# A change to a kernel

A Trainium2 kernel in raw Bass. Each change is traced through the code before it is run; then its result is given, and at the end why.

## The inputs

The reference program's inputs, by name, type and shape:

~~~text
L0_attn_x: float32 [16, 256, 128]
L0_attn_gamma_in: float32 [128]
L0_attn_Wq: float32 [128, 1024]
L0_attn_Wk: float32 [128, 1024]
L0_attn_Wv: float32 [128, 1024]
L0_attn_gnn_w: float32 [2, 64, 64]
L0_attn_gnn_b: float32 [2, 64]
L0_attn_lin_w: float32 [64, 64]
L0_attn_lin_b: float32 [64]
L0_attn_Wo: float32 [1024, 128]
L0_attn_gamma_out: float32 [128]
L0_ffn_norm_weight: float32 [128]
L0_ffn_router_weight: float32 [8, 128]
L0_ffn_gate_up_weight: float32 [8, 704, 128]
L0_ffn_down_weight: float32 [8, 128, 352]
L0_ffn_residual_alpha: float32 []
~~~

## The kernel

This version passes the check below. Parts that the changes do not touch are left out, as marked.

~~~python
from contextlib import ExitStack
import concourse.bass as bass
from concourse import mybir
P = 128
BATCHES, TOKENS, DIM = 16, 256, 128
HEADS, DHEAD = 16, 64
PAIRS = HEADS // 2
TILES = TOKENS // P
HD = HEADS * DHEAD
ALL = BATCHES * TOKENS
EXPERTS, HID = 8, 352
CHOICES = 2
SIDE = TILES * CHOICES
EARLY = BATCHES - 2
ROOM = BATCHES * TILES
FIRST = EARLY * SIDE - EXPERTS
STEPS = BATCHES * SIDE + EXPERTS - 1
DONE = EARLY * SIDE + EXPERTS - 1
BINS = 2 * EXPERTS
RING = 8
CHUNK = 4
CHUNKS_OUT = BATCHES * TILES // CHUNK
CHUNKS_DONE = EARLY * TILES // CHUNK
ROWS = ALL * CHOICES
ROW = DIM + 2
ID, SHARE = DIM, DIM + 1
CLEAR = 8
SLOT_ROWS = (EXPERTS * ROOM + EXPERTS) * P
CHUNKS = [(c, min(P, HID - c)) for c in range(0, HID, P)]
NC = len(CHUNKS)
EPS_LN, EPS_RMS = 1e-5, 1e-6
MASKED = -3.0e38
SCALE = DHEAD ** -0.5
f32, f32r, bf16, u32 = mybir.dt.float32, mybir.dt.float32r, mybir.dt.bfloat16, mybir.dt.uint32
ALU = mybir.AluOpType
ACT = mybir.ActivationFunctionType
X = mybir.AxisListType.X
assert SLOT_ROWS % (CLEAR * P) == 0 and RING % 2 == 0
class Signal:
    def __init__(self, sem, per):
        self.sem, self.per = sem, per
    def wait(self, engine, turn, k):
        engine.wait_ge(self.sem, turn * self.per + k)
def build_program(nc, x, wq, wk, wv, wvT, gnn_w, gnn_b, lin_wT, lin_b, wo, gamma_in, gamma_out,
                  norm_w, routerT, guT, downT, alpha, slots, pairs, out):
    ctx = ExitStack()
    attn = ExitStack()
    def sb(name, shape, dt=f32, where=ctx):
        return where.enter_context(nc.sbuf_tensor(name, shape, dt))
    def sem(name):
        return ctx.enter_context(nc.semaphore(name))
    with ctx:
        bank = [ctx.enter_context(nc.psum_tensor(f"bank{i}", [P, 512], f32)) for i in range(8)]
        x_all = sb("x_all", [P, BATCHES * TILES, DIM])
        y_now = sb("y_now", [P, TILES, DIM])
        ident = sb("ident", [P, P])
        half = sb("half", [P, TILES])
        gout = sb("gout", [P, DIM])
        normw = sb("normw", [P, 1])
        hold = sb("hold", [P, 2])
        warm = sb("warm", [P, 1])
        rtT = sb("rtT", [P, EXPERTS])
        alph = sb("alph", [P, 1])
        lb = sb("lb", [P, 1])
        gin = sb("gin", [P, 1])
        yb = sb("yb", [P, 1])
        yT = sb("yT", [P, TOKENS])
        zT = sb("zT", [P, TOKENS])
        st4 = sb("st4", [P, TILES, 6])
        mv4 = sb("mv4", [P, TILES, 2])
        ve4 = sb("ve4", [P, TILES])
        rs4 = sb("rs4", [P, TILES])
# ... lines 73 to 87 left out
        zero = sb("zero", [P, CLEAR * ROW])
# ... lines 89 to 104 left out
        done = sb("done", [P, EXPERTS])
# ... lines 106 to 120 left out
        gu_lo = sb("gu_lo", [P, EXPERTS, 2 * HID], f32r)
        gu_top = zin[:, :, :].rearrange("p r d -> p (r d)")[:, 0:2 * HID].bitcast(f32r)
# ... lines 123 to 127 left out
        maskf = at("maskf", [P, 2, 2, DHEAD], bf16)
        before_f = at("before_f", [P, P])
        w_hi = at("w_hi", [P, 2, HD], f32r)
        w_lo = at("w_lo", [P, 2, HD], f32r)
        v_hi = at("v_hi", [P, HD], f32r)
        v_lo = at("v_lo", [P, HD], f32r)
        vnat = at("vnat", [P, TILES, HD])
        ea = at("ea", [P, 3, 2, P])
        eb = at("eb", [P, 3, 2, 2 * P])
        deg = at("deg", [P, 3, 4, DHEAD])
        qk = at("qk", [P, 2, 2 * TOKENS])
        gt0 = at("gt0", [P, PAIRS, 2, TOKENS])
        gt1 = at("gt1", [P, PAIRS, 2, P])
        gvT = at("gvT", [P, PAIRS, TOKENS])
        vT = at("vT", [P, PAIRS, TOKENS])
        aT = at("aT", [P, PAIRS, TOKENS])
        f1T = at("f1T", [P, 4, TOKENS])
        g1 = at("g1", [P, 2, TILES, P])
        dT = at("dT", [P, TOKENS])
        z1 = at("z1", [P, 2, TOKENS])
        z2 = at("z2", [P, 2, TOKENS])
        f2T = at("f2T", [P, 4, TOKENS])
        wo_sb = at("wo_sb", [P, PAIRS, P])
        gw = at("gw", [P, 2, P])
        gb = at("gb", [P, 2])
        cy_hi = at("cy_hi", [P, P], f32r)
        cy_lo = at("cy_lo", [P, P], f32r)
        lwo = at("lwo", [P, PAIRS, P])
        pick = at("pick", [P, 2, P], bf16)
        mask = at("mask", [P, 2, TILES, DHEAD], bf16)
        idw = at("idw", [P, 2 * P])
        stat = at("stat", [P, TILES, 6])
        mv_ = at("mv_", [P, TILES, 2])
        ve = at("ve", [P, TILES])
        rstd = at("rstd", [P, TILES])
        xh = at("xh", [P, TILES, DIM])
        xn = at("xn", [P, TILES, DIM])
        xt_hi = at("xt_hi", [P, TOKENS], f32r)
        xt_lo = at("xt_lo", [P, TOKENS], f32r)
        nmax = at("nmax", [P, 3, 4])
        ssum = at("ssum", [P, 3, 4])
        den = at("den", [P, 3, 4])
        rs = at("rs", [P, 3, 4])
        wgt = at("wgt", [P, 3, 4])
        attn.close()
        raw_gu = sb("raw_gu", [P, 2, 2 * HID])
        dn = sb("dn", [P, EXPERTS, NC, DIM])
        gu_hi = sb("gu_hi", [P, EXPERTS, 2 * HID], f32r)
        ssg = sb("ssg", [P, 2, HID])
        shT = sb("shT", [P, 2, NC, P])
        zout = sb("zout", [P, RING, DIM])
        sz_hi = sb("sz_hi", [P, 2, P], f32r)
        sz_lo = sb("sz_lo", [P, 2, P], f32r)
        shid = sb("shid", [P, 2, NC * P])
        passed_by_bin = sb("passed_by_bin", [P, BINS, BINS])
        passed_bin = sb("passed_bin", [P, STEPS - FIRST, BINS])
        counted = sb("counted", [P, STEPS - FIRST, BINS])
        got = sb("got", [P, BATCHES * TILES, CHOICES, DIM])
        w_x0, w_x, w_small, w_fold = sem("w_x0"), sem("w_x"), sem("w_small"), sem("w_fold")
        w_gin, w_raw = sem("w_gin"), [sem(f"w_raw{i}") for i in range(3)]
        w_gu = [sem(f"w_gu{i}") for i in range(2)]
        w_dn = sem("w_dn")
        k_pads, k_half, k_ident, k_idw = sem("k_pads"), sem("k_half"), sem("k_ident"), sem("k_idw")
        k_consts, k_shape, k_dn0 = sem("k_consts"), sem("k_shape"), sem("k_dn0")
        k_high, k_low, k_vlow, k_casts = sem("k_high"), sem("k_low"), sem("k_vlow"), sem("k_casts")
        k_fold, k_kept, k_cy, k_alph = sem("k_fold"), sem("k_kept"), sem("k_cy"), sem("k_alph")
        d_ln = Signal(sem("d_ln"), 8)
        p_ln = Signal(sem("p_ln"), 2)
        s_xt = Signal(sem("s_xt"), 1)
        a_xt = Signal(sem("a_xt"), 1)
        d_xt = Signal(sem("d_xt"), 1)
        s_v = Signal(sem("s_v"), 4)
        a_v = Signal(sem("a_v"), 4)
        s_qk, a_qk = Signal(sem("s_qk"), PAIRS), Signal(sem("a_qk"), PAIRS)
        s_s = Signal(sem("s_s"), PAIRS)
        d_max = Signal(sem("d_max"), 2 * PAIRS)
        a_exp = Signal(sem("a_exp"), 2 * PAIRS)
        d_e = Signal(sem("d_e"), PAIRS)
        d_w = Signal(sem("d_w"), PAIRS)
        p_deg = Signal(sem("p_deg"), PAIRS)
        p_g = Signal(sem("p_g"), PAIRS)
        s_t, a_gt = Signal(sem("s_t"), PAIRS), Signal(sem("a_gt"), PAIRS)
        s_vt, a_vt = Signal(sem("s_vt"), 4), Signal(sem("a_vt"), 4)
        a_d = Signal(sem("a_d"), PAIRS)
        d_d = Signal(sem("d_d"), PAIRS)
        s_deg = Signal(sem("s_deg"), PAIRS)
        d_a = Signal(sem("d_a"), PAIRS)
        s_f1, d_z1 = Signal(sem("s_f1"), PAIRS), Signal(sem("d_z1"), PAIRS)
        a_f1 = Signal(sem("a_f1"), PAIRS)
        s_g1, a_g1 = Signal(sem("s_g1"), PAIRS), Signal(sem("a_g1"), PAIRS)
# ... lines 218 to 229 left out
        w_clear, d_tab, d_pre, d_zt = sem("w_clear"), sem("d_tab"), sem("d_pre"), sem("d_zt")
# ... lines 231 to 238 left out
        k_gu_top, k_gu_hi, k_gu_lo, w_out = sem("k_gu_top"), sem("k_gu_hi"), sem("k_gu_lo"), sem("w_out")
        def xt(t):
            return slice(t * P, (t + 1) * P)
# ... lines 242 to 246 left out
        NORMED = 14
        GAP, ONE_HOT = 3, 7
        TABLE_FIRST, TABLE_REST = 16, 38
        LOGITS, PLACES = slice(0, TILES * EXPERTS), slice(0, (SIDE + 1) * EXPERTS)
        AUX_Z, AUX_LOGITS, AUX_PLACES = slice(P, 3 * P), slice(3 * P, 3 * P + TILES * EXPERTS), \
            slice(3 * P + TILES * EXPERTS, 3 * P + TILES * EXPERTS + (SIDE + 1) * EXPERTS)
        SCORE_BANKS = (1, 2, 6)
        TURNED_BANKS = (4, 5, 3, 4)
        TILE_SCORES = (slice(0, P), slice(P, 3 * P))
        VALUE_BANKS = (3, 4, 5, 3)
        L1_BANK, L2_IN_BANK, L2_BANK = 0, 2, 1
        MIX, DEG = slice(0, TOKENS), slice(TOKENS, 2 * TOKENS)
        def score_bank(n, a):
            return bank[SCORE_BANKS[(2 * n + a) % 3]]
        def live(j):
            return 0 <= j < STEPS
        def used_before(j, slot):
            return (j - slot + RING - 1) // RING
        BY_POOL = (4, 5)
        block = ctx.enter_context(nc.Block())
        @block.sync
        def _(sp):
            xv = x.rearrange("(t p) d -> p t d", p=P)
            sp.dma_start(x_all[:, 0:TILES, :], xv[:, 0:TILES, :]).then_inc(w_x0, 16)
            sp.dma_start(raw[:, 0, :], wq).then_inc(w_raw[0], 16)
            sp.dma_start(raw[:, 1, :], wk).then_inc(w_raw[1], 16)
            sp.dma_start(gin[:, :], gamma_in).then_inc(w_gin, 16)
            sp.dma_start(raw[:, 2, :], wv).then_inc(w_raw[2], 16)
            sp.dma_start(wo_sb[:, :, :], wo.rearrange("(g p) d -> p g d", p=P)).then_inc(w_fold, 16)
            sp.dma_start(wvt[:, :, :], wvT.rearrange("(g p) d -> p g d", p=P)).then_inc(w_fold, 16)
            sp.wait_ge(k_pads, 1)
            for h in range(2):
                at_ = slice(h * DHEAD, (h + 1) * DHEAD)
                sp.dma_start(linT[at_, at_], lin_wT).then_inc(w_fold, 16)
                sp.dma_start(lb[at_, :], lin_b).then_inc(w_fold, 16)
            for h in range(2):
                at_ = slice(h * DHEAD, (h + 1) * DHEAD)
                for l in range(2):
                    sp.dma_start(gw[at_, l, at_], gnn_w[l]).then_inc(w_small, 16)
                    sp.dma_start(gb[at_, l:l + 1], gnn_b[l:l + 1, :].rearrange("o d -> d o")).then_inc(w_small, 16)
            for dst, src in ((normw[:, :], norm_w), (rtT[:, :], routerT),
                             (gout[:, :], gamma_out.to_broadcast([P, DIM])),
# ... lines 289 to 294 stand in the diff
                             zero[:, :]).then_inc(w_clear, 16)
            sp.wait_ge(k_low, 2)
            sp.wait_ge(k_vlow, 2)
            sp.wait_ge(k_casts, 2)
# ... lines 299 to 307 stand in the diff
                    sp.wait_ge(k_gu_lo, EXPERTS - 1 + e)
                else:
                    sp.wait_ge(k_gu_hi, e - 1)
                sp.dma_start(raw_gu[:, e % 2, :], guT[e]).then_inc(w_gu[e % 2], 16)
            ov = out.rearrange("(t p) d -> p t d", p=P)
            pv = pairs[0:ROWS, :].rearrange("(t p c) d -> p t c d", p=P, c=CHOICES)
            def fetch(k):
                t = slice(k * CHUNK, (k + 1) * CHUNK)
                sp.dma_start(got[:, t, :, :], pv[:, t, :, :]).then_inc(w_got[k], 16)
            def store(k):
                if k in BY_POOL:
                    sp.wait_ge(p_sum, BY_POOL.index(k) + 1)
                else:
                    sp.wait_ge(d_sum, sum(i not in BY_POOL for i in range(k)) + 1)
                t = slice(k * CHUNK, (k + 1) * CHUNK)
                sp.dma_start(ov[:, t, :], x_all[:, t, :]).then_inc(w_out, 16)
            def all_rows(j):
                for slot in range(RING):
                    sp.wait_ge(w_row[slot], 16 * used_before(j, slot))
            def load(j, row):
                if j >= RING:
                    sp.wait_ge(w_row[j % RING], 16 * (j // RING))
                sp.dma_start(zin[:, j % RING, :], slots[bass.ds(row, P), :]).then_inc(w_zin[j % RING], 16)
            load_reg = [sp.alloc_register(f"load_row{i}") for i in range(RING)]
            for j in range(STEPS):
                if j == 0:
                    sp.wait_ge(d_tab, TABLE_FIRST)
                if j == FIRST:
                    sp.wait_ge(d_tab, TABLE_REST)
                    z_free.wait(sp, BATCHES, 0)
                if j % RING == 0:
                    n = min(RING, STEPS - j)
                    sp.load(load_reg[:n], step_row[0:1, j:j + n])
                    rows = [sp.snap(r, min_val=0, max_val=SLOT_ROWS - P) for r in load_reg[:n]]
                load(j, rows[j % RING])
            all_rows(DONE)
            for k in range(CHUNKS_DONE):
                fetch(k)
            for k in range(2):
                store(k)
            all_rows(STEPS)
            for k in range(CHUNKS_DONE, CHUNKS_OUT):
                fetch(k)
            for k in range(2, CHUNKS_OUT):
                store(k)
            sp.wait_ge(w_out, 16 * CHUNKS_OUT)
        @block.gpsimd
        def _(pool):
# ... lines 356 to 371 left out
            def low_values():
                pool.wait_ge(k_high, 3)
                for h in range(2):
                    cols = slice(h * 512, (h + 1) * 512)
                    nc.gpsimd.tensor_tensor(v_lo[:, cols], raw[:, 2, cols], v_hi[:, cols].bitcast(f32),
                                            ALU.subtract).then_inc(k_vlow, 1)
            def late_constants():
                nc.gpsimd.memset(zero[:, :], 0.0)
# ... lines 380 to 395 left out
                nc.gpsimd.iota(zero[:, :].rearrange("p (r d) -> p r d", d=ROW)[:, :, ID].bitcast(u32),
                               pattern=[[1, CLEAR]], base=ROWS, channel_multiplier=CLEAR)
                nc.gpsimd.iota(ids[:, :, :], pattern=[[P * CHOICES, BATCHES * TILES], [1, CHOICES]], base=0,
                               channel_multiplier=CHOICES)
                for o, by, base in ((iot, 1, 0), (first_row, ROOM * P, 0), (next_row, ROOM * P, 0), (tile_from, P, 0),
                                    (tile_to, P, P), (step_no, 1, 0)):
                    last = nc.gpsimd.iota(o[:, :], pattern=[[by, o.shape[1]]], base=base, channel_multiplier=0,
                                          allow_small_or_imprecise_dtypes=True)
                last.then_inc(k_consts, 1)
            def deviation(b, step, d_step):
                d_ln.wait(pool, b, d_step)
                nc.gpsimd.tensor_tensor(rstd[:, :], ve[:, :], half[:, 0:TILES], ALU.pow).then_inc(p_ln.sem, 1)
            def graph(b, n):
                s = n % 3
                d_w.wait(pool, b, n + 1)
                nc.gpsimd.tensor_tensor(ea[:, s], ea[:, s],
                                        wgt[:, s, 0:2].unsqueeze(2).to_broadcast([P, 2, P]), ALU.mult)
                nc.gpsimd.tensor_tensor(eb[:, s], eb[:, s],
                                        wgt[:, s, 2:4].unsqueeze(2).to_broadcast([P, 2, 2 * P]),
                                        ALU.mult).then_inc(p_g.sem, 1)
            def degrees(b, n):
                s = n % 3
                if n >= 3:
                    s_deg.wait(pool, b, n - 2)
                nc.gpsimd.tensor_tensor(deg[:, s], den[:, s, :].unsqueeze(2).to_broadcast([P, 4, DHEAD]),
                                        rs[:, s, :].unsqueeze(2).to_broadcast([P, 4, DHEAD]),
                                        ALU.mult).then_inc(p_deg.sem, 1)
            def token_power(p, i):
                d_st.wait(pool, p, POWERS[i])
                nc.gpsimd.tensor_tensor(rs4[:, :], ve4[:, :], half[:, :], ALU.pow).then_inc(p_st.sem, 1)
            def scatter(p, c):
                nc.gpsimd.indirect_dma_start(slots, bass.IndirectOffsetOnAxis(ap=row_now[:, c:c + 1], axis=0),
                                             z4[:, c, :], None).then_inc(z_free.sem, 16)
            def rows_out(j):
                d_zout.wait(pool, j, 1)
                nc.gpsimd.indirect_dma_start(
                    pairs, bass.IndirectOffsetOnAxis(ap=zin[:, j % RING, ID:ID + 1].bitcast(u32), axis=0),
                    zout[:, j % RING, :], None, bounds_check=ROWS - 1, oob_is_err=False).then_inc(w_row[j % RING], 16)
            def total(k, n):
                t = slice(k * CHUNK, (k + 1) * CHUNK)
                pool.wait_ge(w_got[k], 16)
                nc.gpsimd.tensor_tensor(got[:, t, 0, :], got[:, t, 0, :], got[:, t, 1, :], ALU.add).then_inc(p_part, 1)
                pool.wait_ge(p_part, n + 1)
                nc.gpsimd.tensor_tensor(x_all[:, t, :], x_all[:, t, :], got[:, t, 0, :], ALU.add).then_inc(p_sum, 1)
                pool.wait_ge(p_sum, n + 1)
            def gate_up_low(e):
                pool.wait_ge(k_gu_top, e + 1)
# ... lines 443 to 471 stand in the diff
                if before is not None:
                    token_power(before, 0)
                degrees(b, 5)
# ... lines 475 to 489 stand in the diff
                if before is not None:
                    token_power(before, 1)
                if routed is not None:
# ... lines 493 to 498 stand in the diff
            deviation(0, 1, 7)
            low_values()
            late_constants()
            batch(0, None, None, 1)
            p_deg.wait(pool, 0, PAIRS)
            p_ln.wait(pool, 1, 2)
            pool.wait_ge(k_low, 2)
            pool.wait_ge(k_vlow, 2)
            pool.wait_ge(k_casts, 2)
            pool.wait_ge(k_fold, 3)
            nc.gpsimd.memset(dn[CHUNKS[-1][1]:P, :, NC - 1, :], 0.0).then_inc(k_dn0, 1)
            pool.wait_ge(k_dn0, 1)
            batch(1, 0, None, 2)
            pool.wait_ge(w_clear, 16 * (SLOT_ROWS // (CLEAR * P)))
            with pool.Fori(2, BATCHES - 1) as b:
                batch(b, b - 1, b - 2, b + 1)
            batch(BATCHES - 1, BATCHES - 2, BATCHES - 3, None)
            p, last = BATCHES - 2, BATCHES - 1
            for j in range(STEPS + 2):
                if j == 8:
                    d_pl.wait(pool, p, 5)
                    for c in range(SIDE):
                        scatter(p, c)
                if j == 9:
                    token_power(last, 0)
                if j == 14:
                    token_power(last, 1)
                if j == 18:
                    z_free.wait(pool, last, 0)
                    token_power(last, 2)
                if j == 29:
                    d_pl.wait(pool, last, 5)
                    for c in range(SIDE):
                        scatter(last, c)
                if live(j - 2):
                    rows_out(j - 2)
            d_st.wait(pool, last, 11)
            for n, k in enumerate(BY_POOL):
                total(k, n)
        @block.tensor
        def _(pe):
            def product(o, st, mo, first, last, **more):
                nc_mm = nc.tensor.matmul
                return nc_mm(o, st, mo, start=first, stop=last, **more)
            def product3(o, st_hi, st_lo, mo_hi, mo_lo, first=True, last=True, **more):
                product(o, st_hi, mo_lo, first, False, **more)
                product(o, st_lo, mo_hi, False, False, **more)
                return product(o, st_hi, mo_hi, False, last, **more)
            def folded_lin(part):
                if part == 0:
                    pe.wait_ge(w_fold, FOLD_ALL)
                else:
                    pe.wait_ge(k_kept, 1)
                for g in range(4 * part, 4 * part + 4):
# ... lines 553 to 568 left out
            def values(b, c, earlier):
# ... lines 570 to 581 left out
                cols = slice(h * 512, (h + 1) * 512)
                product3(bank[VALUE_BANKS[c]][:, :], xt_hi[:, xt(t)], xt_lo[:, xt(t)],
                         v_hi[:, cols], v_lo[:, cols]).then_inc(s_v.sem, 1)
            def queries_keys(b, n, earlier=None):
# ... lines 586 to 592 left out
                cols = slice(n * P, (n + 1) * P)
# ... lines 594 to 596 left out
            def scores(b, n, before=None, routed=None):
# ... lines 598 to 606 left out
                for h in range(2):
                    for a in range(2):
                        rows = slice(a * DHEAD, (a + 1) * DHEAD)
# ... lines 610 to 612 left out
                for t in range(TILES):
                    for a in range(2):
                        rows = slice(a * DHEAD, (a + 1) * DHEAD)
# ... lines 616 to 642 left out
            def mixed(o, left, n):
                for tile, moving, cols in ((0, gt0, slice(0, TOKENS)), (1, gt1, slice(P, TOKENS))):
                    for a in range(2):
                        rows = slice(a * DHEAD, (a + 1) * DHEAD)
# ... lines 647 to 850 left out
            def sorted_gate_up(j, e):
# ... lines 852 to 854 left out
                def half_of(w, part):
                    return w[:, bass.ds(e, 1), part * HID:(part + 1) * HID].rearrange("p o h -> p (o h)")
                for part in range(2):
                    mm = product3(bank[2 * part + j % 2][:, 0:HID], sz_hi[:, j % 2, :], sz_lo[:, j % 2, :],
                                  half_of(gu_hi, part), half_of(gu_lo, part))
# ... lines 860 to 896 left out
            def sorted_stage():
# ... lines 898 to 906 left out
                pe.wait_ge(k_gu_lo, EXPERTS)
# ... lines 908 to 931 left out
            pe.wait_ge(k_low, 2)
# ... lines 933 to 944 left out
        def _(act):
# ... lines 946 to 951 left out
            def folded_lin(part):
                act.wait_ge(k_fold, part + 1)
                copy(lwo[:, 4 * part:4 * part + 4, :],
# ... lines 955 to 962 left out
            def queries_keys(b, n):
                s_qk.wait(act, b, n + 1)
                copy(qk[:, n % 2, :], bank[0][:, :]).then_inc(a_qk.sem, 1)
            def exps(b, n, a):
                d_max.wait(act, b, 2 * n + 1 + a)
                if n >= 3 and a == 0:
                    s_t.wait(act, b, n - 2)
                s = n % 3
                for t, e in ((0, ea), (1, eb)):
                    i = 2 * t + a
                    done = nc.scalar.activation(e[:, s, a, :], score_bank(n, a)[:, TILE_SCORES[t]], ACT.Exp,
                                                bias=nmax[:, s, i:i + 1], accum_out=ssum[:, s, i:i + 1])
                done.then_inc(a_exp.sem, 1)
            def values_transposed(b, i):
                s_vt.wait(act, b, i + 1)
                copy(vT[:, 2 * i:2 * i + 2, :],
                     bank[TURNED_BANKS[i]][:, :].rearrange("p (n i) -> p n i", n=2)).then_inc(a_vt.sem, 1)
            def graph(b, n):
                s_t.wait(act, b, n + 1)
                copy(gt0[:, n, :, :], bank[3][:, :].rearrange("p (a i) -> p a i", a=2))
                copy(gt1[:, n, :, :], bank[4][:, 0:2 * P].rearrange("p (a i) -> p a i", a=2)).then_inc(a_gt.sem, 1)
            def mixed_values(b, n):
                d_a.wait(act, b, n + 1)
                copy(gvT[:, n, :], bank[5][:, MIX]).then_inc(a_d.sem, 1)
            def gelu1(b, n):
                if isinstance(b, int) and b == 0 and n == 0:
                    act.wait_ge(w_small, SMALL_ALL)
                d_z1.wait(act, b, n + 1)
                if n >= 4:
                    d_z2.wait(act, b, n - 3)
                nc.scalar.activation(f1T[:, n % 4, :], z1[:, n % 2, :], ACT.Gelu,
                                     bias=gb[:, 0:1]).then_inc(a_f1.sem, 1)
            def layer2_in(b, n):
                s_g1.wait(act, b, n + 1)
                if n >= 2:
                    s_h2.wait(act, b, n - 1)
                copy(g1[:, n % 2, :, :],
                     bank[L2_IN_BANK][:, 0:TOKENS].rearrange("p (t d) -> p t d", t=TILES)).then_inc(a_g1.sem, 1)
            def gelu2(b, n):
                d_z2.wait(act, b, n + 1)
                if n >= 4:
                    s_og.wait(act, b, n - 3)
                nc.scalar.activation(f2T[:, n % 4, :], z2[:, n % 2, :], ACT.Gelu,
                                     bias=gb[:, 1:2]).then_inc(a_f2.sem, 1)
            def gate_up_high(e):
                act.wait_ge(w_gu[e % 2], 16 * ((EXPERTS + e) // 2 + 1))
                if e == 0:
                    s_qk.wait(act, BATCHES - 1, PAIRS)
                copy(gu_hi[:, e, :], raw_gu[:, e % 2, :]).then_inc(k_gu_hi, 1)
            def batch(b, before, routed, after):
                exps(b, 0, 0)
                exps(b, 0, 1)
                values(b, 1)
                values(b, 2)
                values(b, 3)
                queries_keys(b, 2)
                values_transposed(b, 0)
                exps(b, 1, 0)
                exps(b, 1, 1)
                values_transposed(b, 1)
                queries_keys(b, 3)
                values_transposed(b, 2)
                values_transposed(b, 3)
                exps(b, 2, 0)
                queries_keys(b, 4)
                if before is None:
                    folded_lin(0)
                if routed is not None:
                    shares_ratio(routed)
                graph(b, 0)
                exps(b, 2, 1)
                exps(b, 3, 0)
                graph(b, 1)
                mixed_values(b, 0)
                exps(b, 3, 1)
                queries_keys(b, 5)
                if before is None:
                    folded_lin(1)
                exps(b, 4, 0)
                queries_keys(b, 6)
                graph(b, 2)
                mixed_values(b, 1)
                exps(b, 4, 1)
                queries_keys(b, 7)
                exps(b, 5, 0)
                exps(b, 5, 1)
                graph(b, 3)
                mixed_values(b, 2)
                exps(b, 6, 0)
                exps(b, 6, 1)
                graph(b, 4)
# ... lines 1054 to 1123 left out
            def silu(j):
# ... lines 1125 to 1127 left out
                nc.scalar.activation(ssg[:, j % 2, :], bank[j % 2][:, 0:HID], ACT.Silu).then_inc(a_silu.sem, 1)
# ... lines 1129 to 1164 left out
        def _(dve):
            V = nc.vector
            def low_weights(n):
                dve.wait_ge(k_high, n + 1)
                V.scalar_tensor_tensor(w_lo[:, n, :], raw[:, n, :], (1.0, SCALE)[n], w_hi[:, n, :].bitcast(f32),
                                       ALU.mult, ALU.subtract).then_inc(k_low, 1)
            def mask_casts():
                dve.wait_ge(k_ident, 1)
                for a in range(2):
                    rows = slice(a * DHEAD, (a + 1) * DHEAD)
# ... lines 1175 to 1240 left out
                                           negate=True)
                done.then_inc(d_max.sem, 1)
            def adjacency(b, n):
                s = n % 3
                a_exp.wait(dve, b, 2 * n + 2)
                if n >= 3:
                    p_deg.wait(dve, b, n - 2)
                V.reciprocal(rs[:, s, :], ssum[:, s, :])
                for a in range(2):
                    V.scalar_tensor_tensor(ea[:, s, a, :], ident[:, :], ssum[:, s, a:a + 1], ea[:, s, a, :],
                                           ALU.mult, ALU.max, accum_out=den[:, s, a:a + 1])
                for a in range(2):
                    done = V.scalar_tensor_tensor(eb[:, s, a, :], idw[:, :], ssum[:, s, 2 + a:3 + a],
                                                  eb[:, s, a, :], ALU.mult, ALU.max,
                                                  accum_out=den[:, s, 2 + a:3 + a])
                done.then_inc(d_e.sem, 1)
            def weights(b, n):
                s = n % 3
                d_e.wait(dve, b, n + 1)
                V.reciprocal(wgt[:, s, :], den[:, s, :]).then_inc(d_w.sem, 1)
            def difference(b, n):
                s_deg.wait(dve, b, n + 1)
                V.tensor_tensor(dT[:, :], bank[5][:, MIX], vT[:, n, :], ALU.subtract).then_inc(d_d.sem, 1)
            def attended(b, n):
                d_d.wait(dve, b, n + 1)
                V.tensor_tensor(aT[:, n, :], bank[5][:, DEG], dT[:, :], ALU.mult).then_inc(d_a.sem, 1)
            def output_bias(b):
                s_y.wait(dve, b, 1)
                V.tensor_scalar(yT[:, :], bank[7][:, 0:TOKENS], yb[:, :], None, ALU.add).then_inc(d_yT.sem, 1)
            def output_kept(b):
                s_yn.wait(dve, b, 1)
                V.tensor_copy(y_now[:, :, :],
                              bank[7][:, 0:TOKENS].rearrange("p (t d) -> p t d", t=TILES)).then_inc(d_y.sem, 1)
            def layer1_out(b, n):
                s_f1.wait(dve, b, n + 1)
                if n >= 2:
                    a_f1.wait(dve, b, n - 1)
                V.tensor_tensor(z1[:, n % 2, :], bank[L1_BANK][:, 0:TOKENS], vT[:, n, :], ALU.add).then_inc(d_z1.sem, 1)
            def layer2_out(b, n):
                s_h2.wait(dve, b, n + 1)
                if n >= 2:
                    a_f2.wait(dve, b, n - 1)
                V.tensor_tensor(z2[:, n % 2, :], bank[L2_BANK][:, 0:TOKENS], f1T[:, n % 4, :],
                                ALU.add).then_inc(d_z2.sem, 1)
            def gate_up_top(e):
# ... lines 1286 to 1294 stand in the diff
                    take_logits(routed, bank[6][:, LOGITS])
                if before is None:
                    small_weights()
                    dve.wait_ge(w_x, 16)
                if after is not None:
                    norm_step(after, 0)
                    norm_step(after, 1)
                if routed is not None:
                    choose(routed, 0)
# ... lines 1304 to 1319 stand in the diff
                maxima(b, 3, 0)
# ... lines 1321 to 1328 stand in the diff
                    output_bias(before)
                maxima(b, 4, 0)
# ... lines 1331 to 1338 stand in the diff
                maxima(b, 5, 1)
                if before is not None:
                    output_kept(before)
# ... lines 1342 to 1349 stand in the diff
                    take_places(routed, bank[7][:, PLACES])
                attended(b, 2)
                layer1_out(b, 0)
                maxima(b, 6, 0)
                maxima(b, 6, 1)
# ... lines 1355 to 1362 stand in the diff
                    norm_tokens(before, 0)
                maxima(b, 7, 1)
                layer1_out(b, 1)
                if before is not None:
                    norm_tokens(before, 1)
# ... lines 1368 to 1375 stand in the diff
                    place_tokens(routed, 0)
                    place_tokens(routed, 1)
                adjacency(b, 7)
                layer1_out(b, 3)
                if after is None:
# ... lines 1381 to 1390 stand in the diff
                    norm_step(after, 2)
                if before is not None:
                    norm_tokens(before, 3)
                layer1_out(b, 4)
# ... lines 1395 to 1400 stand in the diff
                    norm_step(after, 3)
# ... lines 1402 to 1427 stand in the diff
                    x_low(after)
# ... lines 1429 to 1434 stand in the diff
                if before is not None:
                    norm_tokens(before, 11)
                layer2_out(b, 6)
                layer2_out(b, 7)
            class Steps:
                def __init__(self, steps, turn, n):
                    self.steps, self.turn, self.n = steps, turn, n
                def done(self, ins):
                    self.n += 1
                    ins.then_inc(self.steps.sem, 1)
                def ready(self):
                    self.steps.wait(dve, self.turn, self.n)
                def ready_ahead(self):
                    wait_ahead(self.steps, self.turn, self.n)
            def norm_tokens(p, step):
                now = tokens(p)
                x1 = x_all[:, now, :]
                def tile(whole, t):
                    return whole[:, bass.ds(p * TILES + t, 1), :].rearrange("p o d -> p (o d)")
                def y(t):
                    return y_now[:, t, :]
                def x(t):
                    return tile(x_all, t)
                def moments(src, s):
                    if s.n:
                        s.ready_ahead()
                    for t in range(TILES):
                        last = V.bn_stats(st4[:, t, :], src(t))
                    s.done(last)
                def variances(s):
                    s.ready_ahead()
                    for t in range(TILES):
                        last = V.bn_aggr(mv4[:, t, :], st4[:, t, :])
                    s.done(last)
                    s.ready()
                    s.done(V.tensor_scalar(ve4[:, :], mv4[:, :, 1], EPS_LN, None, ALU.add))
                def normalised(src, s, power):
                    p_st.wait(dve, p, power)
                    for t in range(TILES):
                        last = V.tensor_scalar(t4[:, t, :], src(t), mv4[:, t, 0:1], rs4[:, t:t + 1],
                                               ALU.subtract, ALU.mult)
                    s.done(last)
# ... lines 1477 to 1528 left out
            def choose(p, part):
                if part == 0:
# ... lines 1531 to 1537 left out
                elif part == 1:
                    choose(p, 'index')
                    choose(p, 'hot')
                elif part == 'index':
# ... lines 1542 to 1547 left out
                elif part == 'hot':
# ... lines 1549 to 1573 left out
            def place_tokens(p, part):
                if part == 0:
# ... lines 1576 to 1651 left out
            def table_rest(i):
                each = [P, REST, BINS]
                early, late = slice(0, EXPERTS), slice(EXPERTS, BINS)
                rest = slice(FIRST, STEPS)
# ... lines 1656 to 1719 left out
            def sorted_hidden(j):
# ... lines 1721 to 1724 left out
                V.tensor_tensor(shid[:, j % 2, 0:HID], bank[2 + j % 2][:, 0:HID], ssg[:, j % 2, :],
# ... lines 1726 to 1761 left out
            def total(k, n):
                t = slice(k * CHUNK, (k + 1) * CHUNK)
# ... lines 1764 to 1767 left out
            def sorted_stage():
                V.memset(shid[:, :, HID:], 0.0)
# ... lines 1770 to 1803 left out
def kernel(**inputs):
# ... lines 1805 to 1808 left out
    given = dict(
# ... lines 1810 to 1813 left out
        routerT=a["ffn_router_weight"].T, guT=a["ffn_gate_up_weight"].transpose(0, 2, 1),
# ... lines 1815 to 1818 left out
    slots = nc.dram_tensor("slots", (SLOT_ROWS, ROW), f32, kind="Internal").ap()
    pairs = nc.dram_tensor("pairs", (ROWS + CLEAR * P, DIM), f32, kind="Internal").ap()
    out = nc.dram_tensor("out", (ALL, DIM), f32, kind="ExternalOutput").ap()
    build_program(nc, slots=slots, pairs=pairs, out=out, **args)
    r = run_bass_kernel_spmd(nc, [{f"in_{n}": v for n, v in given.items()}], core_ids=[0])
    return r.results[0]["out"].reshape(BATCHES, TOKENS, DIM)
~~~

## The check

Each version is built for the chip and then run in the instruction-level simulator with its race detector on. The run must end, and the outputs must be finite and agree with the reference within bounds. A version can fail by a data race, a semaphore race, a deadlock, NaN or inf, wrong values, a read of memory that it has not written, or a refusal by the build. The simulator fills memory that was never written with NaN and refuses most reads of bytes that still belong to an earlier tile.

## Change 1, to the kernel above

~~~diff
--- before.py
+++ after.py
@@ -289,6 +289,9 @@
                              (alph[:, :], alpha.to_broadcast([P, 1]))):
                 sp.dma_start(dst, src).then_inc(w_small, 16)
             sp.dma_start(x_all[:, TILES:, :], xv[:, TILES:, :]).then_inc(w_x, 16)
+            sp.wait_ge(k_low, 2)
+            for e in range(2):
+                sp.dma_start(raw_gu[:, e, :], guT[e]).then_inc(w_gu[e], 16)
             sp.wait_ge(k_consts, 1)
             for r in range(0, SLOT_ROWS, CLEAR * P):
                 sp.dma_start(slots[r:r + CLEAR * P, :].rearrange("(p r) d -> p (r d)", p=P),
@@ -299,9 +302,8 @@
             sp.wait_ge(k_fold, 3)
             for c, (at_, n) in enumerate(CHUNKS):
                 sp.dma_start(dn[0:n, :, c, :], downT[:, at_:at_ + n, :].rearrange("e p d -> p e d")).then_inc(w_dn, 16)
-            for e in range(EXPERTS):
-                if e >= 2:
-                    sp.wait_ge(k_gu_lo, e - 1)
+            for e in range(2, EXPERTS):
+                sp.wait_ge(k_gu_lo, e - 1)
                 sp.dma_start(raw_gu[:, e % 2, :], guT[e]).then_inc(w_gu[e % 2], 16)
             for e in range(EXPERTS):
                 if e < 2:
@@ -443,29 +445,16 @@
                 nc.gpsimd.tensor_tensor(gu_lo[:, e, :], raw_gu[:, e % 2, :], gu_top.bitcast(f32),
                                         ALU.subtract).then_inc(k_gu_lo, 1)
             def batch(b, before, routed, after):
-                first_pass = before is not None and routed is None
                 graph(b, 0)
-                if first_pass:
-                    gate_up_low(0)
                 degrees(b, 0)
                 graph(b, 1)
-                if first_pass:
-                    gate_up_low(1)
                 degrees(b, 1)
                 graph(b, 2)
-                if first_pass:
-                    gate_up_low(2)
                 degrees(b, 2)
                 graph(b, 3)
-                if first_pass:
-                    gate_up_low(3)
                 degrees(b, 3)
                 graph(b, 4)
-                if first_pass:
-                    gate_up_low(4)
                 graph(b, 5)
-                if first_pass:
-                    gate_up_low(5)
                 degrees(b, 4)
                 if after is not None:
                     deviation(after, 0, 3)
@@ -475,15 +464,11 @@
                 if routed is not None:
                     d_pl.wait(pool, routed, 5)
                 graph(b, 6)
-                if first_pass:
-                    gate_up_low(6)
                 if routed is not None:
                     for c in range(SIDE):
                         scatter(routed, c)
                 degrees(b, 6)
                 graph(b, 7)
-                if first_pass:
-                    gate_up_low(7)
                 degrees(b, 7)
                 if after is not None:
                     deviation(after, 1, 7)
@@ -493,6 +478,9 @@
                     z_free.wait(pool, routed, z_free.per)
                 if before is not None:
                     token_power(before, 2)
+                if before is None:
+                    for e in range(EXPERTS):
+                        gate_up_low(e)
             pool.wait_ge(k_half, 1)
             deviation(0, 0, 3)
             more_constants()
@@ -1286,9 +1274,11 @@
                 dve.wait_ge(w_gu[e % 2], 16 * (e // 2 + 1))
                 if e >= 1:
                     dve.wait_ge(k_gu_lo, e)
-                V.tensor_copy(gu_top, raw_gu[:, e % 2, :]).then_inc(k_gu_top, 1)
+                for part in range(2):
+                    half_ = slice(part * HID, (part + 1) * HID)
+                    done = V.tensor_copy(gu_top[:, half_], raw_gu[:, e % 2, half_])
+                done.then_inc(k_gu_top, 1)
             def batch(b, before, routed, after):
-                first_pass = before is not None and routed is None
                 maxima(b, 0, 0)
                 maxima(b, 0, 1)
                 if routed is not None:
@@ -1304,16 +1294,12 @@
                 adjacency(b, 0)
                 maxima(b, 1, 0)
                 weights(b, 0)
-                if first_pass:
-                    gate_up_top(0)
                 maxima(b, 1, 1)
                 if routed is not None:
                     choose(routed, 1)
                 maxima(b, 2, 0)
                 adjacency(b, 1)
                 weights(b, 1)
-                if first_pass:
-                    gate_up_top(1)
                 maxima(b, 2, 1)
                 if routed is not None:
                     choose(routed, 2)
@@ -1321,8 +1307,6 @@
                 adjacency(b, 2)
                 difference(b, 0)
                 weights(b, 2)
-                if first_pass:
-                    gate_up_top(2)
                 maxima(b, 3, 1)
                 attended(b, 0)
                 if before is not None:
@@ -1331,8 +1315,6 @@
                 adjacency(b, 3)
                 difference(b, 1)
                 weights(b, 3)
-                if first_pass:
-                    gate_up_top(3)
                 maxima(b, 4, 1)
                 attended(b, 1)
                 maxima(b, 5, 0)
@@ -1342,8 +1324,6 @@
                 adjacency(b, 4)
                 difference(b, 2)
                 weights(b, 4)
-                if first_pass:
-                    gate_up_top(4)
                 if before is None:
                     folded_values()
                 if routed is not None:
@@ -1355,8 +1335,6 @@
                 adjacency(b, 5)
                 difference(b, 3)
                 weights(b, 5)
-                if first_pass:
-                    gate_up_top(5)
                 attended(b, 3)
                 maxima(b, 7, 0)
                 if before is not None:
@@ -1368,8 +1346,6 @@
                 adjacency(b, 6)
                 difference(b, 4)
                 weights(b, 6)
-                if first_pass:
-                    gate_up_top(6)
                 attended(b, 4)
                 layer1_out(b, 2)
                 if routed is not None:
@@ -1381,10 +1357,10 @@
                     table_first(0)
                 layer2_out(b, 0)
                 weights(b, 7)
-                if first_pass:
-                    gate_up_top(7)
                 difference(b, 5)
                 attended(b, 5)
+                if before is None:
+                    gate_up_top(0)
                 if before is not None:
                     norm_tokens(before, 2)
                 if after is not None:
@@ -1395,6 +1371,8 @@
                 if after is None:
                     table_first(1)
                 layer2_out(b, 1)
+                if before is None:
+                    gate_up_top(1)
                 if before is not None:
                     norm_tokens(before, 4)
                 if after is not None:
@@ -1402,26 +1380,36 @@
                 if before is not None:
                     norm_tokens(before, 5)
                 layer2_out(b, 2)
+                if before is None:
+                    gate_up_top(2)
                 difference(b, 6)
                 if after is not None:
                     norm_step(after, 4)
                 attended(b, 6)
+                if before is None:
+                    gate_up_top(3)
                 layer1_out(b, 5)
                 if after is None:
                     table_first(2)
                 if before is not None:
                     norm_tokens(before, 6)
                 layer1_out(b, 6)
+                if before is None:
+                    gate_up_top(4)
                 if after is None:
                     table_first(3)
                 if after is not None:
                     norm_step(after, 5)
                 layer2_out(b, 3)
+                if before is None:
+                    gate_up_top(5)
                 if before is not None:
                     norm_tokens(before, 7)
                     norm_tokens(before, 8)
                     norm_tokens(before, 9)
                 layer2_out(b, 4)
+                if before is None:
+                    gate_up_top(6)
                 difference(b, 7)
                 attended(b, 7)
                 if after is not None:
@@ -1429,6 +1417,8 @@
                 if before is not None:
                     norm_tokens(before, 10)
                 layer2_out(b, 5)
+                if before is None:
+                    gate_up_top(7)
                 layer1_out(b, 7)
                 if after is None:
                     table_first(4)
~~~

### Trace

1. The diff hunk by hunk.
- SP, first hunk: adds a wait `k_low >= 2`, then loads `raw_gu[:, 0]` and `raw_gu[:, 1]` (increments on `w_gu[0]`, `w_gu[1]`), ahead of the `k_consts` wait and the clears.
- SP, second hunk: the later loop becomes `range(2, EXPERTS)`, each trip waiting `k_gu_lo >= e - 1`.
- Pool `batch`: removes eight `gate_up_low(e)` from the `before is not None and routed is None` pass (batch 1). All eight go to the end of the `before is None` pass (batch 0).
- DVE `gate_up_top`: one copy into `gu_top` becomes two of 352 columns; `k_gu_top` is raised on the second.
- DVE `batch`: removes eight `gate_up_top(e)` from batch 1 and spreads them over the second half of batch 0.

2. Early loads and `raw_gu`. `raw_gu` is [P, 2, 704] f32, 2 * 704 * 4 = 5632 bytes a partition, and is allocated after `attn.close()`. It therefore can reuse the bytes of attention tensors. Does `k_low >= 2` free those bytes? `low_weights(n)` reads `raw[:, n, :]` after `k_high >= n + 1` and raises `k_low`, so at 2 the reads of `raw[:, 0]` and `raw[:, 1]` (8192 bytes) are over. The declaration of `raw` is in left-out lines, so its address cannot be confirmed; if `raw` opens the region, 5632 is inside 8192. No fault can be rested on this.

3. Counts on `w_gu`. The first two loads bring each semaphore to 16. `gate_up_top(0)` and `(1)` wait `16 * (e // 2 + 1)` = 16. For e = 2 the wait is 32, and SP issues that load after `k_gu_lo >= 1`. For e = 7 the wait is 64 on `w_gu[1]`, the load following `k_gu_lo >= 6`; `raw_gu[:, 1]` was last read by `gate_up_low(5)`, which is the sixth increment. The reload for e = 0 waits `k_gu_lo >= 7`, and `gate_up_high(0)` waits 16 * (8 // 2 + 1) = 80, the fifth load on that slot. The numbers agree.

4. The split copy. `half_` covers 0:352 and 352:704, which is all 704 columns of `gu_top`. The operands are the same SBUF tensors as before. `gate_up_low(e)` waits `k_gu_top >= e + 1`, raised by the later of two copies on one in-order VectorE queue. `done` is local to the function. Each element is written before its subtraction.

5. `gu_top` lives in `zin`. Could the row loads write it early? `load(0, ...)` follows the SP waits `k_gu_lo, EXPERTS - 1 + e` and `k_gu_hi`, so all eight subtractions are past by then.

6. The handshake between DVE and Pool. `gate_up_top(e)` for e >= 1 has `dve.wait_ge(k_gu_lo, e)`. Thus `gate_up_top(1)` stops DVE until Pool has finished `gate_up_low(0)`. Before the change the two sat in matching places on the two queues, one expert per pair. Now Pool runs all eight at the end of `batch(0, None, None, 1)`. What must Pool pass before it reaches e = 0?

7. Pool, batch 0, in order: graphs 0 to 7, degrees 0 to 7, `deviation(1, 0, 3)` after `degrees(b, 4)`, `deviation(1, 1, 7)` after `degrees(b, 7)`, then the new loop.
- `graph(b, 7)` waits `d_w >= 8`, raised by `weights(b, 7)`. DVE issues it before `gate_up_top(0)`.
- `degrees(b, 7)` waits `s_deg >= 5`, the same condition `difference(b, 4)` has already met on DVE.
- `deviation(1, 1, 7)` does `d_ln.wait(pool, 1, 7)`, that is `d_ln >= 1 * 8 + 7 = 15`.

8. Who raises `d_ln` to 15? The prefix and the `ve` it hands over mark `d_ln` as DVE's count through the normalisation, 8 per batch, advanced by `norm_step(after, i)`. In batch 0 DVE's order is: `norm_step(1, 0)`, `norm_step(1, 1)` early; `weights(0, 7)`; `difference(0, 5)`; `attended(0, 5)`; `gate_up_top(0)`; `norm_step(1, 2)`; `table_first` not taken; `layer2_out(0, 1)`; `gate_up_top(1)`; then `norm_step(1, 3)`; `layer2_out(0, 2)`; `gate_up_top(2)`; `norm_step(1, 4)`; and further on `norm_step(1, 5)`.

9. Is count 7 reached by step 2, ahead of the stop? The body of `norm_step` is left out. The printed parts of the protocol bound it: count 3 is the first variance, which Pool turns into a power with `p_ln` 1. Counts 4 to 7 contain the first normalisation and the second statistic, which needs that power; only count 8 comes after count 7. If steps 0 and 1 bring 3, step 2 would have to hold four increments on its own, leaving steps 3, 4 and 5 one increment between them. The even split has 7 at step 3 or 4. The sibling `norm_tokens`, where each step is a small dependent phase, has the same style. So count 7 very likely needs a `norm_step` behind `gate_up_top(1)`.

10. Walk to the stop. DVE finishes `gate_up_top(0)`, so `k_gu_top` = 1. It does `norm_step(1, 2)` and `layer2_out(0, 1)`, then waits `k_gu_lo >= 1`. Pool has done `degrees(0, 7)` and waits `d_ln >= 15`. The missing increments stand behind DVE's wait; `k_gu_lo` = 1 stands behind Pool's wait. No other engine raises `k_gu_lo`: its only printed increment is in `gate_up_low`. Neither moves, whatever the timings. Both queues are strict FIFO as the Trainium skill's tensor-engine page states (ScalarE/VectorE/GpSimdE), so nothing is pulled ahead.

11. A second dependence, briefly. `gate_up_top(2)` needs SP's load for e = 2, which follows `k_vlow`, `k_casts` and `k_fold >= 3`. `folded_values()` on DVE precedes `gate_up_top(0)`; the source of the third `k_fold` increment is left out. It gives no separate finding.

12. Weighing. The loads, counts and split copy hold on the printed lines; the alias of `raw_gu` rests partly on unseen declarations. The cycle between DVE at `gate_up_top(1)` and Pool at `deviation(1, 1, 7)` is independent of schedule and comes in batch 0, before any output. Its one unseen link is which `norm_step` raises `d_ln` to 7, and the step layout makes a late one by far the likelier. The forecast is that the run stops in a deadlock.

Verdict before the run: it deadlocks (chance of passing: 9 in 100).

### Result

The version deadlocked.

~~~text
DeadlockException: Deadlock detected!
simulate(): machine quiescent with 20 timeline(s) still parked — deadlock:
  core 0 I-122: parked on SemWait { wait: SyncWait { sync_type: semaphore, id: 217, ant_name: Some("k_gu_lo"), wait_mode: sem_ge_imm, wait_value: Some(1), wait_reg: None }, receive_overhead_ns: 0 }
  core 0 I-1831: parked on SemWait { wait: SyncWait { sync_type: semaphore, id: 146, ant_name: Some("a_d"), wait_mode: sem_ge_imm, wait_value: Some(7), wait_reg: None }, receive_overhead_ns: 12 }
  core 0 I-7707: parked on SemWait { wait: SyncWait { sync_type: semaphore, id: 149, ant_name: Some("d_a"), wait_mode: sem_ge_imm, wait_value: Some(7), wait_reg: None }, receive_overhead_ns: 8 }
  core 0 I-851: parked on SemWait { wait: SyncWait { sync_type: semaphore, id: 126, ant_name: Some("d_ln"), wait_mode: sem_ge_imm, wait_value: Some(15), wait_reg: None }, receive_overhead_ns: 35 }
[cut]
~~~

## Trying a fix

Steps 8 to 10 found it: the wait for `k_gu_lo` 1 is VectorE in `gate_up_top(1)`, and `d_ln` 15 is Pool in `deviation(1, 1, 7)`. Copies 1 to 4 must follow `norm_step(after, 5)`, the last step, so Pool's count never stands behind them.

~~~diff
--- before.py
+++ after.py
@@ -1372,6 +1372,4 @@
                     table_first(1)
                 layer2_out(b, 1)
-                if before is None:
-                    gate_up_top(1)
                 if before is not None:
                     norm_tokens(before, 4)
@@ -1381,12 +1379,8 @@
                     norm_tokens(before, 5)
                 layer2_out(b, 2)
-                if before is None:
-                    gate_up_top(2)
                 difference(b, 6)
                 if after is not None:
                     norm_step(after, 4)
                 attended(b, 6)
-                if before is None:
-                    gate_up_top(3)
                 layer1_out(b, 5)
                 if after is None:
@@ -1395,6 +1389,4 @@
                     norm_tokens(before, 6)
                 layer1_out(b, 6)
-                if before is None:
-                    gate_up_top(4)
                 if after is None:
                     table_first(3)
@@ -1403,5 +1395,6 @@
                 layer2_out(b, 3)
                 if before is None:
-                    gate_up_top(5)
+                    for e in range(1, 6):
+                        gate_up_top(e)
                 if before is not None:
                     norm_tokens(before, 7)
~~~

At the first copy that waits on `k_gu_lo`, VectorE has issued every `norm_step`, `weights(0, 7)` and `difference(0, 6)`, so Pool can pass its deviation and start the eight subtractions. Counts and expert order stay. The risk is a hidden second fault: SP's load for expert 2 needs `k_fold` 3, whose source is left out, and the early loads reuse attention bytes whose declaration is not printed. Both are likely sound. Chance of passing: 84 in 100.

The patched version failed with a data race.

~~~text
RaceCondition: Serialization hazard (Pool instruction with Q7 core 6 writing SBUF partitions 96-111 then Pool instruction with Q7 core 0 writing SBUF partitions 96-111): the earlier instruction is Pool instruction #74 and engine Pool is only synchronized with Pool instructions through #73 when the current instruction issues; two Q7 cores both reading, or both writing, the same 16 SBUF partitions at the same time can corrupt data and hang the Pool engine (seen on trn2 hardware). Make the Pool engine wait for the earlier instruction's completion before it issues the current one.
Earlier instruction:
I-867 :  PL TensorTensor wait:S[k_gu_top]>=8 out=[dt.float32r@gu_lo_set+4928:[[5632, 128], [1, 704]]] in=[dt.float32@raw_gu_set+704:[[1408, 128], [1, 704]], dt.float32@zin_set:[[1040, 128], [1, 704]]] op=AluOpType.subtract  update:S[k_gu_lo]++1
Current instruction:
[cut]
~~~

### A second try, on top of the first

The deadlock is gone and the first cure stands; a second fault that it hid now shows. The message's earlier instruction, I-867, waits for `k_gu_top` 8 and writes `gu_lo`: it is `gate_up_low(7)` on all partitions, Pool instruction 74, while Pool is synchronized only through 73. The current one starts at partition 96 with core 0, which fits the memset of `dn[CHUNKS[-1][1]:P, ...]`, since 352 - 256 = 96. Core 6 wrote partitions 96-111 in the subtraction. The change put the subtractions at the end of batch 0, directly ahead of this memset, whose waits name no `k_gu_lo`. The repair can supply Pool's wait for count 8, the eighth increment, before the memset. No other printed Pool compute instruction starts above partition 0.

~~~diff
--- before.py
+++ after.py
@@ -495,4 +495,5 @@
             pool.wait_ge(k_casts, 2)
             pool.wait_ge(k_fold, 3)
+            pool.wait_ge(k_gu_lo, EXPERTS)
             nc.gpsimd.memset(dn[CHUNKS[-1][1]:P, :, NC - 1, :], 0.0).then_inc(k_dn0, 1)
             pool.wait_ge(k_dn0, 1)
~~~

The eighth increment of `k_gu_lo` is the completion of `gate_up_low(7)`, so the memset issues after every core has finished. The count cannot be missed or block: all eight increments come from earlier Pool instructions. `k_dn0` already separates the memset from batch 1. What remains is a third fault in later code or in the aliased bytes, which the left-out lines do not exclude. Chance of passing: 85 in 100.

The patched version passed the check.

The run confirms both patches together; the wait was not tried on the first order, and nothing was run on a chip. They cure both faults. Given up is the spread: copies 1 to 5 now stand together.

Two readings in the first try go too far. "must follow" is too strong: a few subtractions ahead of the deviation could also break the cycle. "is VectorE" is unsettled: SP's `sp.wait_ge(k_gu_lo, e - 1)` asks for 1 too.

## Why change 1 failed

A wait must not stand ahead of the increments that the other queue needs first: VectorE and GpSimdE queues are strict FIFO, as the Trainium skill's tensor-engine page states. In the first kernel `gate_up_low(7)` preceded `deviation(after, 1, 7)`. A chip would hang too (not run).

Queue order does not hold one Q7 core back for another, by the skill's GPSIMD page. Batch 1's subtractions used to follow the `k_dn0` wait.

The trace in hindsight. The forecast was right, and steps 8 to 10 decided it. Step 9 rested on the left-out body of `norm_step`, and its "7 at step 3 or 4" was inferred from an even split. The deadlock shows that 7 is not reached by `norm_step(1, 2)`. The patched version shows only that it is reached by `norm_step(1, 5)`. The trace did not look at what follows the moved block on Pool, where the memset of `dn` stood without a wait for the last subtraction. Step 2's doubt about the bytes under `raw_gu` also rested on left-out lines; the passing run reported no race there.

To carry over. When a two-engine handshake is moved to new places in two in-order queues, list for each wait which increments stand behind the other engine's next wait, including unrelated handshakes such as `d_ln` that the moved block now follows. Then check the instruction that now comes after the block: on Pool, if it has a different Q7 core read 16 partitions that the block's last instruction also reads, or write 16 partitions that it also writes, as a different start partition can, it needs a wait for that instruction's completion or an explicit drain.
